# A change to a kernel

A Trainium2 kernel in raw Bass. Each change is traced through the code before it is run; then its result is given, and at the end why.

## The inputs

The reference program's inputs, by name, type and shape:

~~~text
x: float32 [4, 128, 512]
ctx_1024: float32 [4, 2048, 512]
_lenS2: int32 [4]
L0_xattn_Wq: float32 [512, 1024]
L0_xattn_Wk: float32 [512, 1024]
L0_xattn_Wv: float32 [512, 1024]
L0_xattn_Wo: float32 [1024, 512]
L0_xattn_q_norm_w: float32 [64]
L0_xattn_k_norm_w: float32 [64]
L0_attn_w_qkv: float32 [512, 3, 16, 64]
L0_attn_b_qkv: float32 [3, 16, 64]
L0_attn_w_out: float32 [16, 64, 512]
L0_attn_b_out: float32 [512]
L0_ffn_w_gate: float32 [1536, 512]
L0_ffn_w_up: float32 [1536, 512]
L0_ffn_w_down: float32 [512, 1536]
~~~

## The kernel

This version passes the check below. Parts that the changes do not touch are left out, as marked.

~~~python
from contextlib import ExitStack
import concourse.bass as bass
from concourse import mybir
F32 = mybir.dt.float32
F32R = mybir.dt.float32r
F16 = mybir.dt.float16
BF16 = mybir.dt.bfloat16
I32 = mybir.dt.int32
ALU = mybir.AluOpType
ACT = mybir.ActivationFunctionType
AX_X = mybir.AxisListType.X
ABSMAX = bass.bass_isa.ReduceOp.absmax
P = 128
B = 4
D = 512
KD = D // P
S = 2048
HEADS, HD = 16, 64
E = HEADS * HD
# ... lines 20 to 25 left out
GROUPS = HEADS // 2
# ... lines 27 to 29 left out
CTX_RAWS, KTS, VS, PROBS, PTS, QS = 4, 6, 11, 6, 3, 3
PIECES = 3 * 12
WGROUP = 4
# ... lines 33 to 38 left out
MIN_SCALE = 1e-12
ROUND = 1.5 * 2.0 ** 23
VW = HD + 1
FF = 1536
KF = FF // P
# ... lines 44 to 47 left out
C_UP, W_UP = 256.0, 8192.0
CW = 1.0 / (C_UP * W_UP)
Q_UP, K_UP, V_UP, P_UP = 32.0, 1024.0, 16.0, 4096.0
# ... lines 51 to 56 left out
def wait(eng, semaphore, value):
    if not isinstance(value, int) or value > 0:
        eng.wait_ge(semaphore, value)
def program(nc, x, ctx_t, lens, wq, wk, wv, wo, q_norm, k_norm, w_qkv, b_qkv, w_out, b_out,
            w_gate, w_up, w_down, out):
    with ExitStack() as whole:
        of_stage = [None, []]
        def sb(name, shape, dt, ctx=whole):
            return ctx.enter_context(nc.sbuf_tensor(name, shape, dt))
        def sems(ctx, names):
            handles = [nc.alloc_semaphore(n) for n in names.split()]
            if ctx is not of_stage[0]:
                of_stage[:] = [ctx, []]
                def give_back(held=of_stage[1]):
                    nc.clear_and_free_semaphores(held)
                    nc.all_engine_barrier()
                ctx.callback(give_back)
            of_stage[1].extend(handles)
            return handles
        pair = [whole.enter_context(nc.psum_tensor(f"pair{i}", [P, 4, 256], F32)) for i in range(3)]
        bank = [pair[i // 2][:, 2 * (i % 2):2 * (i % 2) + 2, :].rearrange("p a n -> p (a n)") for i in range(6)]
        bank += [whole.enter_context(nc.psum_tensor(f"bank{i}", [P, 512], F32)) for i in (6, 7)]
        resid = sb("resid", [P, B, D], F32)
        q_kept = nc.dram_tensor("q_kept", [B, HALVES, P, 2, HH, P], F16, kind="Internal").ap()
        w_kept = nc.dram_tensor("w_kept", [PIECES, P, 2 * D], F16, kind="Internal").ap()
        ident = sb("ident", [P, P], F32)
        ident16 = sb("ident16", [P, P], F16)
        half_neg = sb("half_neg", [P, 64], F32)
        side_kept = nc.dram_tensor("side_kept", [SIDES, P, 2 * D], F16, kind="Internal").ap()
        x_tops, bqk = sb("x_tops", [P, B], F32), sb("bqk", [P, HEADS], F32)
        raws = sb("raws", [P, CTX_RAWS * D], F32)
# ... lines 88 to 96 left out
        wt = [w_qkv_at[:, j // 8, j // 2 % 4, j % 2 * E:(j % 2 + 1) * E] if j < 16 else w_qkv_at[:, (j - 16) // 4, j % 4, 2 * E:3 * E]
              for j in range(2 * KF)]
        wt = [t.rearrange("p (a i) -> p a i", i=P) for t in wt]
        side_in = sems(whole, " ".join(f"side_in{i}" for i in range(DRAINED // 4)))
        ot_in = sems(whole, "ot_in0 ot_in1")
        xt_in = sems(whole, " ".join(f"xt_in{i}" for i in range(B)))
        wt_in = sems(whole, " ".join(f"wt_in{i}" for i in range(PIECES // WGROUP)))
        with ExitStack() as attn:
            ot = sb("ot", [P, B, 2, GROUPS, P], F16, attn)
            o_parts = [sb(f"o_parts{i}", [P, 2, P], F16, attn) for i in range(2)]
            prologue(nc, sems, sb, bank, locals())
# ... lines 108 to 115 stand in the diff
        wq_hi, wq_lo = (sb(n, [P, KD, E], F32R, c) for n in ("wq_hi", "wq_lo"))
        raw = [sb(f"w_raw{i}", [P, E], F32, c) for i in range(RAWS)]
# ... lines 118 to 121 left out
        xn = sb("xn", [P, B, D], F32, c)
        xt_hi, xt_lo = (sb(n, [P, KD, B * P], F32R, c) for n in ("xt_hi", "xt_lo"))
# ... lines 124 to 128 left out
        q_n, q_w = ([xn[:, 2 * j + i, :].rearrange("p (h d) -> p h d", h=HH) for i in range(2)] for j in range(2))
# ... lines 130 to 132 left out
        w_in = sems(c, " ".join(f"w_in{i}" for i in range(RAWS)))
        consts, stat, agg, v_eps, rs, x_n, x_tr, x_hi, x_lo = sems(
            c, "consts stat agg v_eps rs x_n x_tr x_hi x_lo")
        wh_done, wl_done, wnorm = sems(c, "wh_done wl_done wnorm")
        qp_done, sq_done, raw_done, ss_done, ms_done, rinv_done, qn_done, qw_done = sems(
# ... lines 138 to 142 left out
        block = c.enter_context(nc.Block())
# ... lines 144 to 154 left out
        def _(sp):
            for b in range(B):
                sp.dma_start(resid[:, b, :], g["x"][b]).then_inc(x_in, 16)
            for i, n in enumerate(("q_norm", "k_norm")):
                sp.dma_start(qk_norm[:, i, :], g[n].partition_broadcast(P)).then_inc(norm_in, 16)
            for j in range(3 * KD):
                wait(sp, wl_done, j - RAWS + 1)
                sp.dma_start(raw[j % RAWS][:, :], g[("wq", "wk", "wv")[j // KD]].rearrange(
                    "(k p) n -> p k n", p=P)[:, j % KD, :]).then_inc(w_in[j % RAWS], 16)
            for m in range(UNITS):
                sp.wait_ge(st_a, m + 1)
                sp.wait_ge(st_b, m + 1)
                sp.dma_start(g["q_kept"][unit(m)[0], unit(m)[1]], q_st[m % 2][:, :, :, :]).then_inc(q_out[m % 2], 16)
            for i in range(2):
                sp.wait_ge(q_out[i], 16 * UNITS // 2)
        @block.gpsimd
        def _(pool):
            nc.gpsimd.memset(ident[:, :], 0.0).then_inc(consts, 1)
            nc.gpsimd.memset(ident16[:, :], 0.0).then_inc(consts, 1)
            nc.gpsimd.memset(half_neg[:, :], -0.5).then_inc(consts, 1)
            pool.wait_ge(consts, 3)
            for t in (ident, ident16):
                nc.gpsimd.affine_select(out=t[:, :], in_=t[:, :], compare_op=ALU.not_equal, fill=1.0, base=0,
                                        pattern=[[-1, P]], channel_multiplier=1).then_inc(consts, 1)
            pool.wait_ge(agg, B)
            nc.gpsimd.tensor_scalar(var_eps[:, :], mean_var[:, :, 1], LN_EPS, None, ALU.add).then_inc(v_eps, 1)
            pool.wait_ge(v_eps, 1)
            nc.gpsimd.tensor_tensor(rstd[:, :], var_eps[:, :], half_neg[:, 0:B], ALU.pow).then_inc(rs, 1)
            pool.wait_ge(wnorm, 1)
            for n in range(UNITS + 1):
                if n < UNITS:
                    pool.wait_ge(ss_done, n + 1)
                    nc.gpsimd.tensor_scalar(q_ms[:, n, :], q_ss[:, n, :], 1.0 / HD, RMS_EPS, ALU.mult,
                                            ALU.add).then_inc(ms_done, 1)
                    pool.wait_ge(ms_done, n + 1)
                    nc.gpsimd.tensor_tensor(q_rinv[:, n, :], q_ms[:, n, :], half_neg[:, 0:HH],
                                            ALU.pow).then_inc(rinv_done, 1)
                if n >= 1:
                    m = n - 1
                    pool.wait_ge(qn_done, m + 1)
                    wait(pool, lo_done, m - 1)
                    nc.gpsimd.tensor_tensor(q_w[m % 2][:, :, :], q_n[m % 2][:, :, :],
                                            norm_w[:, :].unsqueeze(1).to_broadcast([P, HH, HD]),
                                            ALU.mult).then_inc(qw_done, 1)
        @block.tensor
        def _(pe):
            pe.wait_ge(consts, 5)
            for b in range(B):
                pe.wait_ge(x_n, b + 1)
                for k in range(KD):
                    mm = nc.tensor.transpose(bank[b][:, k * P:(k + 1) * P], xn[:, b, k * P:(k + 1) * P], ident[:, :])
                mm.then_inc(x_tr, 1)
            for n in range(UNITS + 3):
                if n < UNITS:
                    b, half, _ = unit(n)
                    pe.wait_ge(x_lo, min(n + 1, B))
                    wait(pe, raw_done, n - 3)
                    project(nc, bank[n % 4][:, :], [xt_hi[:, k, b * P:(b + 1) * P] for k in range(KD)],
                            [xt_lo[:, k, b * P:(b + 1) * P] for k in range(KD)],
                            [wq_hi[:, k, half * 512:(half + 1) * 512] for k in range(KD)],
                            [wq_lo[:, k, half * 512:(half + 1) * 512] for k in range(KD)],
                            (lambda k: pe.wait_ge(wl_done, k + 1)) if n == 0 else None).then_inc(qp_done, 1)
                if n >= 3:
                    m = n - 3
                    pe.wait_ge(lo_done, m + 1)
                    pe.wait_ge(hi2_done, m + 1)
                    wait(pe, st_a, m)
                    for h in range(HH):
                        mm = nc.tensor.transpose(t_a[:, h * P:(h + 1) * P],
                                                 stack[m % 2][:, h, 0:2, :].rearrange("p a d -> p (a d)"), ident16[:, :])
                    mm.then_inc(tr_a, 1)
                    wait(pe, st_b, m)
                    for h in range(HH):
                        mm = nc.tensor.transpose(t_b[:, h * P:(h + 1) * P],
                                                 stack[m % 2][:, h, 1:3, :].rearrange("p a d -> p (a d)"), ident16[:, :])
                    mm.then_inc(tr_b, 1)
# ... lines 231 to 326 left out
def project(nc, to, x_hi, x_lo, w_hi, w_lo, between=None):
    n = len(x_hi)
    for k in range(n):
        if between:
            between(k)
        nc.tensor.matmul(to, x_hi[k], w_hi[k], start=(k == 0), stop=False)
        nc.tensor.matmul(to, x_hi[k], w_lo[k], start=False, stop=False)
        mm = nc.tensor.matmul(to, x_lo[k], w_hi[k], start=False, stop=(k == n - 1))
    return mm
def cross_attention(nc, sems, sb, bank, g):
    with ExitStack() as c:
        half_neg, wkv_hi, wkv_lo, ctx_raw, ctx_hi, ctx_lo = (
            g[n] for n in ("half_neg", "wkv_hi", "wkv_lo", "ctx_raw", "ctx_hi", "ctx_lo"))
        resid, ot, xt, wo_at, w_qkv_at, side_kept, side_in, ot_in, xt_in, o_parts, bqk = (
            g[n] for n in ("resid", "ot", "xt", "wo_at", "w_qkv_at", "side_kept", "side_in", "ot_in", "xt_in", "o_parts", "bqk"))
# ... lines 342 to 369 left out
        NB = D // BLOCK
# ... lines 371 to 375 left out
        w_up = [sb(f"w_up{i}", [P, NB], F32, c) for i in range(2)]
        xn = [w_raw[i][:, :, :].rearrange("p a i -> p (a i)") for i in range(2)]
        xn_parts = w_parts
        rec_done, oh_done, ol_done, op_done, r_done, stat, agg, v_eps, rs, xn_done, xh_done, xl_done = sems(
            c, "o_rec_done o_high_done o_low_done op_done r_done ln1_stat ln1_agg ln1_v_eps ln1_rs xn_done xh_done xl_done")
# ... lines 381 to 392 left out
        lens_in, ready, lens_done, left_done, mask_done = sems(c, "lens_in ready lens_done left_done mask_done")
# ... lines 394 to 397 left out
        pt_in = sems(c, " ".join(f"pt_in{i}" for i in range(PTS)))
# ... lines 399 to 404 left out
        turned = [bank[4 + i][:, :].bitcast(F16) for i in range(2)]
        block = c.enter_context(nc.Block())
# ... lines 407 to 436 left out
        def side_rows(j):
# ... lines 438 to 442 left out
            return g["w_qkv"][k * P:(k + 1) * P, n * D:(n + 1) * D]
        def side_home(j):
# ... lines 445 to 447 left out
            return w_qkv_at[:, :, k, n * D:(n + 1) * D]
        def weight(lag, slot):
            b, at = divmod(slot - lag, 2 * CHUNKS * GROUPS)
            j, at = divmod(at - 2 * W_FIRST, 2 * W_EVERY)
            return W_BATCH * b + j if at == 0 and 0 <= j < W_BATCH and 0 <= b < B else None
# ... lines 453 to 459 stand in the diff
            sp.dma_start(lens_i[:, :], g["lens"].partition_broadcast(P)).then_inc(lens_in, 16)
            def load(j):
# ... lines 462 to 466 left out
            for t in range(2):
                sp.dma_start(bqk[:, :].rearrange("p (i t) -> p i t", t=2)[:, :, t],
                             g["b_qkv"][t * E:(t + 1) * E].rearrange("(i p) -> p i", p=P),
                             allow_slow_non_contiguous=True).then_inc(bqk_in[0], 16)
            for slot in range(-1, LAST):
                if (n := part(EXP_LAG + 1, slot)) is not None and n < PE_TURNS:
# ... lines 473 to 510 left out
                if (u := whole_unit(4, slot)) is not None:
                    sp.wait_ge(ol_done, u + 1)
# ... lines 513 to 748 left out
        def _(pe):
            for slot in range(LAST):
                d = slot // 2
                if d < PROJS:
# ... lines 753 to 762 left out
                    mm.then_inc(proj_done, 1)
                if (n := part(PV_LAG, slot)) is not None:
# ... lines 765 to 773 left out
                    to = o_new[:, h, :]
                    for t in range(TILES):
# ... lines 776 to 778 left out
                        mm = nc.tensor.matmul(to, lo, v_hi[at % VS][:, t, h, :], start=False,
                                              stop=(k == CHUNKS - 1 and t == TILES - 1))
                    mm.then_inc(pv_done, 1)
                if (n := part(SCORE_LAG, slot)) is not None:
# ... lines 783 to 788 left out
                    for i in range(2):
                        mm = nc.tensor.matmul(scores[:, :], q_st[u % QS][:, i, h, :],
                                              kt[at % KTS][:, h, :], start=(i == 0), stop=(i == 1))
                    mm.then_inc(s_done, 1)
                if (n := part(EXP_LAG + 2, slot)) is not None and n >= PE_TURNS:
# ... lines 794 to 798 left out
                    for i in range(2 * TILES):
                        mm = nc.tensor.transpose(turned[n % 2][:, i * P:(i + 1) * P],
                                                 p_parts[n % PTS][:, i // TILES, i % TILES * P:(i % TILES + 1) * P], ident16[:, :])
                    mm.then_inc(pt_turned, 1)
                for b in range(2):
# ... lines 804 to 812 left out
                    for k in range(first, first + 2):
                        hi, lo = (ot[:, b, i, k, :] for i in range(2))
                        nc.tensor.matmul(bank[b][:, :], hi, wo_at[:, 0, k, :], start=(k == 0), stop=False)
                        nc.tensor.matmul(bank[b][:, :], hi, wo_at[:, 1, k, :], start=False, stop=False)
# ... lines 817 to 847 stand in the diff
        NORMS = [("out", 2), ("out", 3)] + [("again", b) for b in range(B)]
        RING = ([("qk", 0, i) for i in range(2)] + [("out", 2)] + [("qk", 0, i) for i in range(2, 7)] + [("out", 3)]
# ... lines 850 to 852 left out
        at = {key: n for n, key in enumerate(RING)}
        split_no = {key: sum(k[0] in ("qk", "v") for k in RING[:n + 1]) for n, key in enumerate(RING)}
        xn2 = raws[:, :].rearrange("p (b n) -> p b n", b=B)
        qk_hi, qk_lo = (sb(n, [P, HEADS, B * P], F16, c) for n in ("qk_hi", "qk_lo"))
        v_hi, v_lo = (sb(n, [P, B, HEADS, VW], F16, c) for n in ("att_v_hi", "att_v_lo"))
        probs = [sb(f"att_probs{i}", [P, 4, P], F32, c) for i in range(4)]
        p_parts = [sb(f"att_parts{i}", [P, 2, 4 * P], F16, c) for i in range(3)]
        pt = [sb(f"att_pt{i}", [P, 8, P], F16, c) for i in range(3)]
# ... lines 861 to 863 left out
        xn = [sb(f"att_xn{i}", [P, D], F32, c) for i in range(2)]
# ... lines 865 to 876 left out
        bv_in, b_out_in, bv_hi_done, bv_lo_done, ready, zeroed, b_added = sems(
            c, "bv_in b_out_in bv_hi_done bv_lo_done att_ready zeroed b_added")
        w_out_in = sems(c, "w_out_in0 w_out_in1")
        pt_in = sems(c, " ".join(f"att_pt_in{i}" for i in range(3)))
        ots_in = sems(c, "ots_in0 ots_in1")
        s_done, max_done, neg_done, exp_done, ph_done, pl_done, pv_done = sems(
            c, "att_s att_max_done att_neg att_exp att_ph att_pl att_pv")
        rec_done, o_done, oh_done, ol_done = sems(c, "att_rec_done att_o att_oh att_ol")
        stat, agg, v_eps, rs, xn_done, xh_done, xl_done, top_done = sems(
# ... lines 886 to 888 left out
        block = c.enter_context(nc.Block())
# ... lines 890 to 1001 left out
        def _(pe):
# ... lines 1003 to 1019 left out
            def values(b, n):
# ... lines 1021 to 1033 left out
                mm.then_inc(ring_done, 1)
            def out_projected(key, parts, weights):
                to = placed(key)
                for k in range(GROUPS):
# ... lines 1038 to 1040 left out
                    mm = nc.tensor.matmul(to[:, :], lo, weights[:, 0, k, :], start=False, stop=(k == GROUPS - 1))
                mm.then_inc(ring_done, 1)
# ... lines 1043 to 1052 left out
            def scored(b):
                pe.wait_ge(ring_free, at["qk", b // 2, 15] + 1)
                s = slice(b * P, (b + 1) * P)
                for i in range(GROUPS):
                    if i % 4 == 0:
                        for a in range(2):
                            j = 2 * (i // 4) + a
                            wait(pe, exp_done, 4 * (4 * (b - 1) + j + 1))
                            nc.tensor.matmul(score_bank(j)[:, :], less[:, :], beyond[:, :, :].rearrange("p h k -> p (h k)"),
                                             start=True, stop=False)
                    for q, k in ((qk_hi, qk_hi), (qk_hi, qk_lo), (qk_lo, qk_hi)):
                        for a in range(2):
                            rows = slice(HD * a, HD * (a + 1))
                            mm = nc.tensor.matmul(score_bank(2 * (i // 4) + a)[:, i % 4 * P:(i % 4 + 1) * P], q[rows, 2 * i, s],
                                                  k[rows, 2 * i + 1, s], start=False, stop=(i % 4 == 3 and q is qk_lo))
                    if i % 4 == 3:
                        mm.then_inc(s_done, 1)
            def valued(n):
# ... lines 1071 to 1075 left out
                for i in range(4):
                    h = 8 * (j // 2) + 2 * i + j % 2
                    hi, lo, to = pt[n % 3][:, i, :], pt[n % 3][:, 4 + i, :], pv[:, j % 2, i, :]
                    nc.tensor.matmul(to, hi, v_hi[:, b, h, :], start=True, stop=False)
# ... lines 1080 to 1085 stand in the diff
                if i == 7:
                    out(3)
                queries_keys(0, i)
# ... lines 1089 to 1092 left out
            for i in range(16):
                if i in (2, 5, 9, 12):
                    n = 2 * (2, 5, 9, 12).index(i)
# ... lines 1096 to 1108 left out
            valued(10)
            valued(11)
# ... lines 1111 to 1118 stand in the diff
                key, s = ("qk", half, i), slice(half * HALF, (half + 1) * HALF)
                act.wait_ge(ring_done, at[key] + 1)
                nc.scalar.activation(qk_hi[:, i, s], bank_of(key)[:, 0:HALF], ACT.Identity, bias=bqk[:, i:i + 1]).then_inc(ring_hi, 1)
            def high_v(b, n):
                key = ("v", b, n)
                act.wait_ge(ring_done, at[key] + 1)
                nc.scalar.activation(v_hi[:, b, 8 * n:8 * n + 8, 0:HD], bank_of(key)[:, :].rearrange("p (h e) -> p h e", h=8),
                                     ACT.Copy).then_inc(ring_hi, 1)
            def x_high(m):
                act.wait_ge(xn_done, m + 1)
                nc.scalar.activation(xn_parts[m][:, 0, :], xn[m][:, :], ACT.Copy).then_inc(xh_done, 1)
            def powers(n):
                act.wait_ge(neg_done, n + 1)
                wait(act, pl_done, n - 3)
                for i in range(4):
                    nc.scalar.activation(probs[n % 4][:, i, :], score_bank(n % 4)[:, i * P:(i + 1) * P], ACT.Exp, scale=SCALE,
                                         bias=neg_max[n % 2][:, i:i + 1]).then_inc(exp_done, 1)
                act.wait_ge(exp_done, 4 * (n + 1))
                wait(act, pt_in[n % 3], 16 * (n // 3))
                nc.scalar.activation(p_parts[n % 3][:, 0, :], probs[n % 4][:, :, :].rearrange("p h k -> p (h k)"),
                                     ACT.Copy).then_inc(ph_done, 1)
            def o_high(n):
                act.wait_ge(o_done, n + 1)
                wait(act, ots_in[n % 2], 16 * (n // 2))
                nc.scalar.activation(o_parts[n % 2][:, 0, :], o_n[n % 2][:, :, :].rearrange("p h e -> p (h e)"),
                                     ACT.Copy).then_inc(oh_done, 1)
            act.wait_ge(bv_in, 16)
            nc.scalar.activation(bv_hi[0:1, :], bv_row[0:1, :], ACT.Copy, scale=W2_UP).then_inc(bv_hi_done, 1)
            act.wait_ge(ready, 5)
# ... lines 1148 to 1184 left out
        def _(dve):
# ... lines 1186 to 1227 left out
            def divided(n):
# ... lines 1229 to 1233 left out
                nc.vector.tensor_tensor(o_n[n % 2][:, :, :].rearrange("p (h a) e -> p a h e", a=2), pv[:, :, :, 0:HD],
                                        rec[n % 2][:, :, :].unsqueeze(3).to_broadcast([P, 2, 4, HD]), ALU.mult).then_inc(o_done, 1)
            dve.wait_ge(bv_hi_done, 1)
            nc.vector.scalar_tensor_tensor(bv_lo[0:1, :], bv_row[0:1, :], W2_UP, bv_hi[0:1, :], ALU.mult,
                                           ALU.subtract).then_inc(bv_lo_done, 1)
# ... lines 1239 to 1287 left out
            summed(("again", 3))
            normed(("again", 3))
# ... lines 1290 to 1494 stand in the diff
                pe.wait_ge(ol_done, k + 1)
# ... lines 1496 to 1506 stand in the diff
    import concourse.bacc as _bacc
    from concourse import mybir as _mybir
# ... lines 1509 to 1512 left out
    laid = {
# ... lines 1514 to 1518 left out
        "w_qkv": whole("L0_attn_w_qkv").reshape(D, 3 * E), "b_qkv": whole("L0_attn_b_qkv").reshape(3 * E),
# ... lines 1520 to 1530 left out
~~~

## The check

Each version is built for the chip and then run in the instruction-level simulator with its race detector on. The run must end, and the outputs must be finite and agree with the reference within bounds. A version can fail by a data race, a semaphore race, a deadlock, NaN or inf, wrong values, a read of memory that it has not written, or a refusal by the build. The simulator fills memory that was never written with NaN and refuses most reads of bytes that still belong to an earlier tile.

## Change 1, to the kernel above

~~~diff
--- before.py
+++ after.py
@@ -108,8 +108,7 @@
             cross_attention(nc, sems, sb, bank, locals())
             self_attention(nc, sems, sb, bank, locals())
         wd = sb("wd", [P, KF // KD, 2, KD, KD, P], F16)
-        ffn_xn = raws[:, :].rearrange("p (b n) -> p b n", b=B)
-        feed_forward(nc, sems, sb, bank, locals(), ffn_xn, x_tops, out)
+        feed_forward(nc, sems, sb, bank, locals(), out)
 def prologue(nc, sems, sb, bank, g):
     with ExitStack() as c:
         resid, ident, ident16, half_neg = g["resid"], g["ident"], g["ident16"], g["half_neg"]
@@ -453,7 +452,7 @@
         def weight_rows(j):
             i, k = divmod(j, KF)
             if i < 2:
-                return (g["w_up"], g["w_gate"])[i][k * P:(k + 1) * P, :]
+                return (g["w_gate"], g["w_up"])[i][k * P:(k + 1) * P, :]
             return g["w_down"][k // (KF // KD) * P:(k // (KF // KD) + 1) * P, k % (KF // KD) * D:(k % (KF // KD) + 1) * D]
         @block.sync
         def _(sp):
@@ -817,31 +816,9 @@
                         mm = nc.tensor.matmul(bank[b][:, :], lo, wo_at[:, 0, k, :], start=False, stop=(k == GROUPS - 1))
                     if first + 2 == GROUPS:
                         mm.then_inc(op_done, 1)
-def turn_rows(nc, sems, sb, c, tag, rows, rows_done, ident, banks, kind=F32R):
-    xt_hi, xt_lo = (sb(tag + n, [P, KD, B * P], kind, c) for n in ("_xt_hi", "_xt_lo"))
-    as_f32 = (lambda t: t.bitcast(F32)) if kind == F32R else (lambda t: t)
-    x_tr, x_hi, x_lo = sems(c, " ".join(tag + n for n in ("_x_tr", "_x_hi", "_x_lo")))
-    def tensor(pe):
-        for b in range(B):
-            if rows_done is not None:
-                pe.wait_ge(rows_done, b + 1)
-            for k in range(KD):
-                mm = nc.tensor.transpose(banks[b][:, k * P:(k + 1) * P], rows[:, b, k * P:(k + 1) * P], ident[:, :])
-            mm.then_inc(x_tr, 1)
-    def scalar(act):
-        for b in range(B):
-            act.wait_ge(x_tr, b + 1)
-            nc.scalar.activation(xt_hi[:, :, b * P:(b + 1) * P], banks[b][:, :].rearrange("p (k q) -> p k q", k=KD),
-                                 ACT.Copy).then_inc(x_hi, 1)
-    def vector(dve):
-        for b in range(B):
-            dve.wait_ge(x_hi, b + 1)
-            nc.vector.tensor_tensor(xt_lo[:, :, b * P:(b + 1) * P], banks[b][:, :].rearrange("p (k q) -> p k q", k=KD),
-                                    as_f32(xt_hi[:, :, b * P:(b + 1) * P]), ALU.subtract).then_inc(x_lo, 1)
-    return xt_hi, xt_lo, tensor, scalar, vector, x_lo
 def self_attention(nc, sems, sb, bank, g):
     with ExitStack() as c:
-        resid, half_neg, x_tops, bqk = (g[n] for n in ("resid", "half_neg", "x_tops", "bqk"))
+        resid, half_neg, x_tops, bqk, ident = (g[n] for n in ("resid", "half_neg", "x_tops", "bqk", "ident"))
         xt, ot, w, w_out_at, raws = (g[n] for n in ("xt", "ot", "w_qkv_at", "wo_at", "raws"))
         side_in, side_kept, ot_in, xt_in, wt_in = (g[n] for n in ("side_in", "side_kept", "ot_in", "xt_in", "wt_in"))
         HALF = 2 * P
@@ -1080,6 +1057,11 @@
                     nc.tensor.matmul(to, hi, v_lo[:, b, h, :], start=False, stop=False)
                     mm = nc.tensor.matmul(to, lo, v_hi[:, b, h, :], start=False, stop=True)
                 mm.then_inc(pv_done, 1)
+            def rows_turned(b):
+                pe.wait_ge(exp_done, 16 * B)
+                pe.wait_ge(xn_done, 2 + b + 1)
+                for k in range(KD):
+                    nc.tensor.transpose(bank[2 + k][:, b * P:(b + 1) * P], xn2[:, b, k * P:(k + 1) * P], ident[:, :])
             for i in range(16):
                 if i == 2:
                     out(2)
@@ -1111,8 +1093,12 @@
             again(1)
             for n in range(12, 16):
                 valued(n)
+            rows_turned(0)
             again(2)
+            rows_turned(1)
             again(3)
+            rows_turned(2)
+            rows_turned(3)
         @block.scalar
         def _(act):
             def high_qk(half, i):
@@ -1290,205 +1276,95 @@
 def bank_pair(pair):
     return pair[:, :, :].rearrange("p (a t) n -> p a (t n)", a=2)[:, :, 0:4 * VW].rearrange("p a (h v) -> p a h v", v=VW)
 QMAX = 32767.0
-def feed_forward(nc, sems, sb, bank, g, xn, x_tops, out):
+def feed_forward(nc, sems, sb, bank, g, out):
     I16, U16 = mybir.dt.int16, mybir.dt.uint16
+    UNIT = 1.0 / 65536.0
+    X, GATE, ACTED, UP, PRODUCT = range(5)
+    UP_ACT, UP_POOL = (5, 7, 9, 11), (1, 2, 3, 4, 6, 8, 10)
     with ExitStack() as c:
-        resid, ident = g["resid"], g["ident"]
+        resid, ident, x_tops, wt, wd, wt_in = (g[n] for n in ("resid", "ident", "x_tops", "wt", "wd", "wt_in"))
+        y = g["raws"][:, :].rearrange("p (b n) -> p b n", b=B)
         up_raw = sb("up_raw", [P, KF, B * P], F32, c)
         gate_raw = sb("gate_raw", [P, KF, B * P], F32, c)
-        top2 = sb("top2", [P, 2], F32, c)
-        x_scale = sb("x_scale", [P, 1], F32, c)
-        ffn_in(nc, sems, sb, bank, g, xn, x_tops, up_raw, gate_raw, top2, x_scale)
-        ffn_out(nc, sems, sb, bank, g, up_raw, gate_raw, top2, x_scale, out)
-def scale_of(nc, dve, top, times, to, inverse, tmp, done, at):
-    nc.vector.tensor_scalar(tmp, top, times, 1.0 / QMAX, ALU.mult, ALU.mult).then_inc(done, 1)
-    dve.wait_ge(done, at + 1)
-    nc.vector.tensor_scalar(to, tmp, MIN_SCALE, None, ALU.max).then_inc(done, 1)
-    dve.wait_ge(done, at + 2)
-    nc.vector.reciprocal(inverse, to).then_inc(done, 1)
-    dve.wait_ge(done, at + 3)
-    return at + 3
-def ffn_in(nc, sems, sb, bank, g, xn, x_tops, up_raw, gate_raw, top2, x_scale):
-    I16 = mybir.dt.int16
-    PAIRS = 2 * KF
-    with ExitStack() as c:
-        ident, wt, wt_in = g["ident"], g["wt"], g["wt_in"]
-        x_top, x_gtop, x_tmp, x_inv = (sb(n, [P, 1], F32, c) for n in ("x_top", "x_gtop", "x_tmp", "x_inv"))
-        xi = sb("xi", [P, B, D], I16, c)
-        xf = sb("xf", [P, B, D], F32, c)
-        rows_done, top_done, all_done, sc_done, xi_done = sems(c, "rows_done top_done all_done sc_done xi_done")
-        xt_hi, xt_lo, turn_pe, turn_act, turn_dve, x_lo = turn_rows(nc, sems, sb, c, "ffn", xf, rows_done, ident, bank, F16)
-        tops = sb("tops", [P, 2, KF], F32, c)
-        y_done, kept_done, tops_done, mine_done, both_done = sems(c, "ffn_y ffn_kept tops_done mine_done both_done")
-        top_mine = sb("top_mine", [P, 2], F32, c)
+        up_i, gate_i = (sb(n, [P, KF, B * P], I16, c) for n in ("up_i", "gate_i"))
+        xi = up_i
+        x_hi, x_lo = (sb(n, [P, KD, B * P], F16, c) for n in ("ffn_x_hi", "ffn_x_lo"))
+        sig = [sb(f"sig{i}", [P, B * P], F32, c) for i in range(2)]
+        sig_i = [sb(f"sig_i{i}", [P, B * P], U16, c) for i in range(2)]
+        o_hi = [sb(f"o_hi{i}", [P, B * P], F16, c) for i in range(3)]
+        o_lo = [sb(f"o_lo{i}", [P, B * P], F16, c) for i in range(3)]
+        ones_row = sb("ones_row", [P, P], F32, c)
+        tops = sb("tops", [P, 4, KF], F32, c)
+        mine, one, tq, scale, inv, raw_inv = (sb(n, [P, 5], F32, c) for n in ("mine", "one", "top_q", "f_scale", "f_inv", "f_raw_inv"))
+        y_scale = sb("y_scale", [P, 1], F32, c)
+        both = sb("both", [P, 1], F32, c)
+        ready, mine_done, tr_done, one_done, spread_done = sems(c, "f_ready mine_done f_tr one_done spread_done")
+        scale_done, inv_done, raw_done, tq_done, both_done, ysc_done = sems(
+            c, "f_scale_done f_inv_done f_raw_done tq_done both_done ysc_done")
+        xi_act, xi_dve, xh_done, x_done = sems(c, "xi_act xi_dve f_xh x_done")
+        y_done, kept_done, tops_done = sems(c, "f_y_done kept_done tops_done")
+        gate_done, sig_done, sigi_done, act_done, t3_done = sems(
+            c, "gate_done sig_done sigi_done act_done t3_done")
+        gi_done, up_act, up_dve, up_pool, prod_done, t4_done = sems(
+            c, "gi_done up_act up_dve up_pool prod_done t4_done")
+        oi_done, oh_done, ol_done, down_done, rows_done, sent = sems(c, "oi_done f_oh_done f_ol_done down_done rows_done sent")
+        turned, spread = bank[0], bank[1]
+        ring = (bank[6], bank[7], bank[2], bank[3])
+        down = (bank[4], bank[5], bank[2], bank[3])
         block = c.enter_context(nc.Block())
         @block.sync
         def _(sp):
             for j in range(2 * KF, PIECES):
                 n = j - 2 * KF
-                sp.dma_start(g["wd"][:, n % (KF // KD), :, :, n // (KF // KD), :].rearrange("p a k o -> p (a k) o"),
+                sp.dma_start(wd[:, n % (KF // KD), :, :, n // (KF // KD), :].rearrange("p a k o -> p (a k) o"),
                              g["w_kept"][j].rearrange("p (a i) -> p a i", i=P)).then_inc(wt_in[j // WGROUP], 16)
+            for b in range(B):
+                sp.wait_ge(rows_done, b + 1)
+                sp.dma_start(out[b], y[:, b, :]).then_inc(sent, 16)
+            sp.wait_ge(sent, 16 * B)
         @block.gpsimd
         def _(pool):
-            pool.wait_ge(top_done, 1)
-            nc.gpsimd.partition_all_reduce(x_gtop[:, :], x_top[:, :], P, ABSMAX).then_inc(all_done, 1)
-            pool.wait_ge(mine_done, 1)
-            nc.gpsimd.partition_all_reduce(top2[:, :], top_mine[:, :], P, ABSMAX).then_inc(both_done, 1)
-        @block.vector
-        def _(dve):
-            nc.vector.tensor_reduce(x_top[:, :], x_tops[:, :], AX_X, ALU.max).then_inc(top_done, 1)
-            dve.wait_ge(all_done, 1)
-            scale_of(nc, dve, x_gtop[:, :], 1.0, x_scale[:, :], x_inv[:, :], x_tmp[:, :], sc_done, 0)
-            for b in range(B):
-                nc.vector.tensor_scalar(xi[:, b, :], xn[:, b, :], x_inv[:, 0:1], None, ALU.mult).then_inc(xi_done, 1)
-            for b in range(B):
-                dve.wait_ge(xi_done, b + 1)
-                nc.vector.tensor_copy(xf[:, b, :], xi[:, b, :]).then_inc(rows_done, 1)
-            turn_dve(dve)
-            for m in range(PAIRS):
-                dve.wait_ge(kept_done, m + 1)
-                src = (up_raw, gate_raw)[m // KF][:, m % KF, :]
-                nc.vector.tensor_reduce(tops[:, m // KF, m % KF:m % KF + 1], src, AX_X, ALU.max,
-                                        apply_absolute_value=True).then_inc(tops_done, 1)
-            dve.wait_ge(tops_done, PAIRS)
-            nc.vector.tensor_reduce(top_mine[:, :], tops[:, :, :], AX_X, ALU.max).then_inc(mine_done, 1)
-        @block.scalar
-        def _(act):
-            turn_act(act)
-            for m in range(PAIRS):
-                act.wait_ge(y_done, m + 1)
-                nc.scalar.activation((up_raw, gate_raw)[m // KF][:, m % KF, :], bank[4 + m % 4][:, :],
-                                     ACT.Copy, scale=1.0 / W_UP).then_inc(kept_done, 1)
+            nc.gpsimd.memset(ones_row[:, :], 1.0).then_inc(ready, 1)
+            for k in range(KF):
+                pool.wait_ge(sig_done, k + 1)
+                wait(pool, act_done, k - 1)
+                nc.gpsimd.tensor_scalar(sig_i[k % 2][:, :], sig[k % 2][:, :], 65536.0, None, ALU.mult).then_inc(sigi_done, 1)
+            pool.wait_ge(raw_done, 3)
+            for k in UP_POOL:
+                nc.gpsimd.tensor_scalar(up_i[:, k, :], up_raw[:, k, :], raw_inv[:, UP:UP + 1], None, ALU.mult).then_inc(up_pool, 1)
         @block.tensor
         def _(pe):
-            turn_pe(pe)
-            pe.wait_ge(x_lo, B)
-            for m in range(PAIRS):
+            def tops_turned(i):
+                pe.wait_ge(mine_done, i + 1)
+                nc.tensor.transpose(turned[0:1, 0:P], mine[:, i:i + 1], ident[:, :]).then_inc(tr_done, 1)
+            def top_spread(i):
+                pe.wait_ge(one_done, i + 1)
+                nc.tensor.matmul(spread[:, i:i + 1], ones_row[0:1, :], one[0:1, i:i + 1], start=True, stop=True).then_inc(spread_done, 1)
+            def between(m, k):
+                if m == 0:
+                    pe.wait_ge(x_done, k + 1)
+                if (m, k) == (KF, 2):
+                    tops_turned(GATE)
+                if (m, k) == (KF + 1, 0):
+                    top_spread(GATE)
+                if (m, k) == (2 * KF - 1, 1):
+                    tops_turned(ACTED)
+                if (m, k) == (2 * KF - 1, 3):
+                    top_spread(ACTED)
+            tops_turned(X)
+            pe.wait_ge(ready, 1)
+            top_spread(X)
+            for m in range(2 * KF):
                 if m % WGROUP == 0:
                     pe.wait_ge(wt_in[m // WGROUP], 16 * WGROUP)
                 wait(pe, kept_done, m - 3)
-                project(nc, bank[4 + m % 4][:, :], [wt[m][:, k, :] for k in range(KD)],
-                        [wt[m][:, KD + k, :] for k in range(KD)], [xt_hi[:, k, :] for k in range(KD)],
-                        [xt_lo[:, k, :] for k in range(KD)]).then_inc(y_done, 1)
-def ffn_out(nc, sems, sb, bank, g, up_raw, gate_raw, top2, x_scale, out):
-    I16, U16 = mybir.dt.int16, mybir.dt.uint16
-    UNIT = 1.0 / 65536.0
-    with ExitStack() as c:
-        resid = g["resid"]
-        up_i, gate_i = (sb(n, [P, KF, B * P], I16, c) for n in ("up_i", "gate_i"))
-        sig = [sb(f"sig{i}", [P, B * P], F32, c) for i in range(2)]
-        sig_i = [sb(f"sig_i{i}", [P, B * P], U16, c) for i in range(2)]
-        o_hi = [sb(f"o_hi{i}", [P, B * P], F16, c) for i in range(3)]
-        o_lo = [sb(f"o_lo{i}", [P, B * P], F16, c) for i in range(3)]
-        y_scale = sb("y_scale", [P, 1], F32, c)
-        wd, wt_in = g["wd"], g["wt_in"]
-        y = sb("y_rows", [P, B, D], F32, c)
-        tmp2, scale2, inv2, raw_inv2 = (sb(n, [P, 2], F32, c) for n in ("tmp2", "scale2", "inv2", "raw_inv2"))
-        tops3, tops4 = (sb(n, [P, KF], F32, c) for n in ("tops3", "tops4"))
-        top3, gtop3, tmp3, scale3, inv3, raw_inv3 = (sb(n, [P, 1], F32, c) for n in
-                                                     ("top3", "gtop3", "tmp3", "scale3", "inv3", "raw_inv3"))
-        top4, gtop4, tmp4, scale4, inv4, raw_inv4, both_sc = (
-            sb(n, [P, 1], F32, c) for n in ("top4", "gtop4", "tmp4", "scale4", "inv4", "raw_inv4", "both_sc"))
-        pool_up_done, ysc_done = sems(c, "pool_up_done ysc_done")
-        sc_done, inv_done, up_done, gate_done, sig_done, sigi_done, act_done, t3_done, m3_done, g3_done = sems(
-            c, "o_sc o_inv up_done gate_done sig_done sigi_done act_done t3_done m3_done g3_done")
-        inv3_done, gi_done, prod_done, t4_done, m4_done, g4_done, inv4_done, oi_done, oh_done, ol_done, down_done, y_done, sent = sems(
-            c, "inv3_done gi_done prod_done t4_done m4_done g4_done inv4_done oi_done oh_done ol_done down_done y_done sent")
-        block = c.enter_context(nc.Block())
-        @block.sync
-        def _(sp):
-            for b in range(B):
-                sp.wait_ge(y_done, b + 1)
-                sp.dma_start(out[b], y[:, b, :]).then_inc(sent, 16)
-            sp.wait_ge(sent, 16 * B)
-        on_act = [k for k in range(KF) if k % 3 == 2]
-        @block.gpsimd
-        def _(pool):
-            pool.wait_ge(inv_done, 1)
-            for k in range(KF):
-                if k not in on_act:
-                    nc.gpsimd.tensor_scalar(up_i[:, k, :], up_raw[:, k, :], raw_inv2[:, 0:1], None,
-                                            ALU.mult).then_inc(pool_up_done, 1)
-            pool.wait_ge(m3_done, 1)
-            nc.gpsimd.partition_all_reduce(gtop3[:, :], top3[:, :], P, ABSMAX).then_inc(g3_done, 1)
-            pool.wait_ge(m4_done, 1)
-            nc.gpsimd.partition_all_reduce(gtop4[:, :], top4[:, :], P, ABSMAX).then_inc(g4_done, 1)
-        @block.vector
-        def _(dve):
-            at = scale_of(nc, dve, top2[:, :], x_scale[:, 0:1], scale2[:, :], inv2[:, :], tmp2[:, :], sc_done, 0)
-            nc.vector.tensor_scalar(raw_inv2[:, :], inv2[:, :], x_scale[:, 0:1], None, ALU.mult).then_inc(inv_done, 1)
-            def top_of_gate(k):
-                dve.wait_ge(act_done, k + 1)
-                nc.vector.tensor_reduce(tops3[:, k:k + 1], gate_raw[:, k, :], AX_X, ALU.max,
-                                        apply_absolute_value=True).then_inc(t3_done, 1)
-            for k in range(KF):
-                dve.wait_ge(sig_done, k + 1)
-                nc.vector.tensor_scalar(sig_i[k % 2][:, :], sig[k % 2][:, :], 65536.0, None, ALU.mult).then_inc(sigi_done, 1)
-                if k >= 1:
-                    top_of_gate(k - 1)
-                dve.wait_ge(sigi_done, k + 1)
-                nc.vector.scalar_tensor_tensor(gate_raw[:, k, :], gate_i[:, k, :], scale2[:, 1:2], sig_i[k % 2][:, :],
-                                               ALU.mult, ALU.mult).then_inc(act_done, 1)
-            top_of_gate(KF - 1)
-            dve.wait_ge(t3_done, KF)
-            nc.vector.tensor_reduce(top3[:, :], tops3[:, :], AX_X, ALU.max).then_inc(m3_done, 1)
-            dve.wait_ge(g3_done, 1)
-            at = scale_of(nc, dve, gtop3[:, :], UNIT, scale3[:, :], inv3[:, :], tmp3[:, :], sc_done, at)
-            nc.vector.tensor_scalar(raw_inv3[:, :], inv3[:, :], UNIT, None, ALU.mult).then_inc(inv3_done, 1)
-            dve.wait_ge(up_done, len(on_act))
-            dve.wait_ge(pool_up_done, KF - len(on_act))
-            def top_of_product(k):
-                dve.wait_ge(prod_done, k + 1)
-                nc.vector.tensor_reduce(tops4[:, k:k + 1], gate_raw[:, k, :], AX_X, ALU.max,
-                                        apply_absolute_value=True).then_inc(t4_done, 1)
-            for k in range(KF):
-                dve.wait_ge(gi_done, k + 1)
-                nc.vector.tensor_tensor(gate_raw[:, k, :], gate_i[:, k, :], up_i[:, k, :], ALU.mult).then_inc(prod_done, 1)
-                if k >= 1:
-                    top_of_product(k - 1)
-            top_of_product(KF - 1)
-            dve.wait_ge(t4_done, KF)
-            nc.vector.tensor_reduce(top4[:, :], tops4[:, :], AX_X, ALU.max).then_inc(m4_done, 1)
-            nc.vector.tensor_scalar(both_sc[:, :], scale3[:, :], scale2[:, 0:1], None, ALU.mult).then_inc(m4_done, 1)
-            dve.wait_ge(m4_done, 2)
-            dve.wait_ge(g4_done, 1)
-            at = scale_of(nc, dve, gtop4[:, :], both_sc[:, 0:1], scale4[:, :], inv4[:, :], tmp4[:, :], sc_done, at)
-            nc.vector.tensor_scalar(raw_inv4[:, :], inv4[:, :], both_sc[:, 0:1], None, ALU.mult).then_inc(inv4_done, 1)
-            nc.vector.tensor_scalar(y_scale[:, :], scale4[:, :], 1.0 / W_UP, None, ALU.mult).then_inc(ysc_done, 1)
-            for k in range(KF):
-                dve.wait_ge(oi_done, k + 1)
-                wait(dve, down_done, k - 2)
-                nc.vector.tensor_copy(o_hi[k % 3][:, :], up_i[:, k, :]).then_inc(oh_done, 1)
-                dve.wait_ge(oh_done, k + 1)
-                nc.vector.tensor_tensor(o_lo[k % 3][:, :], up_i[:, k, :], o_hi[k % 3][:, :],
-                                        ALU.subtract).then_inc(ol_done, 1)
-            dve.wait_ge(ysc_done, 1)
-            for b in range(B):
-                dve.wait_ge(down_done, KF + b)
-                nc.vector.scalar_tensor_tensor(y[:, b, :], bank[b][:, :], y_scale[:, 0:1], resid[:, b, :], ALU.mult,
-                                               ALU.add).then_inc(y_done, 1)
-        @block.scalar
-        def _(act):
-            act.wait_ge(inv_done, 1)
-            def gate_int(k):
-                nc.scalar.activation(gate_i[:, k, :], gate_raw[:, k, :], ACT.Copy, scale=raw_inv2[:, 1:2]).then_inc(gate_done, 1)
-            gate_int(0)
-            for k in range(KF):
-                if k + 1 < KF:
-                    gate_int(k + 1)
-                act.wait_ge(gate_done, k + 1)
-                wait(act, sigi_done, k - 1)
-                nc.scalar.activation(sig[k % 2][:, :], gate_i[:, k, :], ACT.Sigmoid, scale=scale2[:, 1:2]).then_inc(sig_done, 1)
-                if k in on_act:
-                    nc.scalar.activation(up_i[:, k, :], up_raw[:, k, :], ACT.Copy, scale=raw_inv2[:, 0:1]).then_inc(up_done, 1)
-            act.wait_ge(inv3_done, 1)
-            for k in range(KF):
-                nc.scalar.activation(gate_i[:, k, :], gate_raw[:, k, :], ACT.Copy, scale=raw_inv3[:, 0:1]).then_inc(gi_done, 1)
-            act.wait_ge(inv4_done, 1)
-            for k in range(KF):
-                nc.scalar.activation(up_i[:, k, :], gate_raw[:, k, :], ACT.Copy, scale=raw_inv4[:, 0:1]).then_inc(oi_done, 1)
-        @block.tensor
-        def _(pe):
+                project(nc, ring[m % 4][:, :], [wt[m][:, k, :] for k in range(KD)], [wt[m][:, KD + k, :] for k in range(KD)],
+                        [x_hi[:, k, :] for k in range(KD)], [x_lo[:, k, :] for k in range(KD)],
+                        lambda k, m=m: between(m, k)).then_inc(y_done, 1)
+            tops_turned(UP)
+            top_spread(UP)
+            tops_turned(PRODUCT)
+            top_spread(PRODUCT)
             for i in range(2 * KF // WGROUP, PIECES // WGROUP):
                 pe.wait_ge(wt_in[i], 16 * WGROUP)
             for k in range(KF):
@@ -1496,11 +1372,141 @@
                 for b in range(B):
                     at = slice(b * P, (b + 1) * P)
                     down_hi, down_lo = (wd[:, k // KD, part, k % KD, :, :] for part in range(2))
-                    nc.tensor.matmul(bank[b][:, :], o_hi[k % 3][:, at], down_hi, start=(k == 0), stop=False)
-                    nc.tensor.matmul(bank[b][:, :], o_hi[k % 3][:, at], down_lo, start=False, stop=False)
-                    mm = nc.tensor.matmul(bank[b][:, :], o_lo[k % 3][:, at], down_hi, start=False, stop=(k == KF - 1))
+                    nc.tensor.matmul(down[b][:, :], o_hi[k % 3][:, at], down_hi, start=(k == 0), stop=False)
+                    nc.tensor.matmul(down[b][:, :], o_hi[k % 3][:, at], down_lo, start=False, stop=False)
+                    mm = nc.tensor.matmul(down[b][:, :], o_lo[k % 3][:, at], down_hi, start=False, stop=(k == KF - 1))
                     if b == B - 1 or k == KF - 1:
                         mm.then_inc(down_done, 1)
+        @block.scalar
+        def _(act):
+            def kept(m):
+                act.wait_ge(y_done, m + 1)
+                nc.scalar.activation((gate_raw, up_raw)[m // KF][:, m % KF, :], ring[m % 4][:, :], ACT.Copy,
+                                     scale=1.0 / W_UP).then_inc(kept_done, 1)
+            def gate_int(k):
+                nc.scalar.activation(gate_i[:, k, :], gate_raw[:, k, :], ACT.Copy, scale=raw_inv[:, GATE:GATE + 1]).then_inc(gate_done, 1)
+            act.wait_ge(inv_done, X + 1)
+            for k in range(1, KD):
+                nc.scalar.activation(xi[:, k, :], bank[2 + k][:, :], ACT.Copy, scale=inv[:, X:X + 1]).then_inc(xi_act, 1)
+            for m in range(KF + 1):
+                kept(m)
+            act.wait_ge(raw_done, 1)
+            gate_int(0)
+            for k in range(KF):
+                if k + 1 < KF:
+                    gate_int(k + 1)
+                act.wait_ge(gate_done, k + 1)
+                wait(act, sigi_done, k - 1)
+                nc.scalar.activation(sig[k % 2][:, :], gate_i[:, k, :], ACT.Sigmoid, scale=scale[:, GATE:GATE + 1]).then_inc(sig_done, 1)
+                if k + 2 < KF:
+                    kept(KF + 1 + k)
+            kept(2 * KF - 1)
+            act.wait_ge(raw_done, 2)
+            for k in range(KF):
+                nc.scalar.activation(gate_i[:, k, :], gate_raw[:, k, :], ACT.Copy, scale=raw_inv[:, ACTED:ACTED + 1]).then_inc(gi_done, 1)
+                if k == UP_ACT[0]:
+                    act.wait_ge(raw_done, 3)
+                if k in UP_ACT:
+                    nc.scalar.activation(up_i[:, k, :], up_raw[:, k, :], ACT.Copy, scale=raw_inv[:, UP:UP + 1]).then_inc(up_act, 1)
+            act.wait_ge(raw_done, 4)
+            for k in range(KF):
+                nc.scalar.activation(up_i[:, k, :], gate_raw[:, k, :], ACT.Copy, scale=raw_inv[:, PRODUCT:PRODUCT + 1]).then_inc(oi_done, 1)
+        @block.vector
+        def _(dve):
+            def top_of_all(i):
+                dve.wait_ge(tr_done, i + 1)
+                nc.vector.tensor_reduce(one[0:1, i:i + 1], turned[0:1, 0:P], AX_X, ALU.max).then_inc(one_done, 1)
+                dve.wait_ge(spread_done, i + 1)
+            def scaled(i, times):
+                nc.vector.tensor_scalar(scale[:, i:i + 1], spread[:, i:i + 1], times, MIN_SCALE, ALU.mult, ALU.max).then_inc(scale_done, 1)
+                dve.wait_ge(scale_done, i + 1)
+                nc.vector.reciprocal(inv[:, i:i + 1], scale[:, i:i + 1]).then_inc(inv_done, 1)
+                dve.wait_ge(inv_done, i + 1)
+            def raw_inverse(i, times):
+                nc.vector.tensor_scalar(raw_inv[:, i:i + 1], inv[:, i:i + 1], times, None, ALU.mult).then_inc(raw_done, 1)
+            def top(to, src, done):
+                nc.vector.tensor_reduce(to, src, AX_X, ALU.max, apply_absolute_value=True).then_inc(done, 1)
+            nc.vector.tensor_reduce(mine[:, X:X + 1], x_tops[:, :], AX_X, ALU.max).then_inc(mine_done, 1)
+            top_of_all(X)
+            scaled(X, 1.0 / QMAX)
+            nc.vector.tensor_scalar(xi[:, 0, :], bank[2][:, :], inv[:, X:X + 1], None, ALU.mult).then_inc(xi_dve, 1)
+            for k in range(KD):
+                if k == 0:
+                    dve.wait_ge(xi_dve, 1)
+                else:
+                    dve.wait_ge(xi_act, k)
+                nc.vector.tensor_copy(x_hi[:, k, :], xi[:, k, :]).then_inc(xh_done, 1)
+                dve.wait_ge(xh_done, k + 1)
+                nc.vector.tensor_tensor(x_lo[:, k, :], xi[:, k, :], x_hi[:, k, :], ALU.subtract).then_inc(x_done, 1)
+            nc.vector.tensor_scalar(tq[:, 0:1], scale[:, X:X + 1], 1.0 / QMAX, None, ALU.mult).then_inc(tq_done, 1)
+            def top_of_raw(m):
+                dve.wait_ge(kept_done, m + 1)
+                top(tops[:, m // KF, m % KF:m % KF + 1], (gate_raw, up_raw)[m // KF][:, m % KF, :], tops_done)
+            for m in range(KF):
+                top_of_raw(m)
+            dve.wait_ge(tops_done, KF)
+            nc.vector.tensor_reduce(mine[:, GATE:GATE + 1], tops[:, 0, :], AX_X, ALU.max).then_inc(mine_done, 1)
+            dve.wait_ge(tq_done, 1)
+            top_of_all(GATE)
+            scaled(GATE, tq[:, 0:1])
+            raw_inverse(GATE, scale[:, X:X + 1])
+            for k in range(KF):
+                dve.wait_ge(sigi_done, k + 1)
+                nc.vector.scalar_tensor_tensor(gate_raw[:, k, :], gate_i[:, k, :], scale[:, GATE:GATE + 1], sig_i[k % 2][:, :],
+                                               ALU.mult, ALU.mult).then_inc(act_done, 1)
+                if k < KF - 1:
+                    top_of_raw(KF + k)
+                dve.wait_ge(act_done, k + 1)
+                top(tops[:, 2, k:k + 1], gate_raw[:, k, :], t3_done)
+            dve.wait_ge(t3_done, KF)
+            nc.vector.tensor_reduce(mine[:, ACTED:ACTED + 1], tops[:, 2, :], AX_X, ALU.max).then_inc(mine_done, 1)
+            top_of_all(ACTED)
+            scaled(ACTED, UNIT / QMAX)
+            raw_inverse(ACTED, UNIT)
+            top_of_raw(2 * KF - 1)
+            dve.wait_ge(tops_done, 2 * KF)
+            nc.vector.tensor_reduce(mine[:, UP:UP + 1], tops[:, 1, :], AX_X, ALU.max).then_inc(mine_done, 1)
+            top_of_all(UP)
+            scaled(UP, tq[:, 0:1])
+            raw_inverse(UP, scale[:, X:X + 1])
+            nc.vector.tensor_scalar(both[:, :], scale[:, ACTED:ACTED + 1], scale[:, UP:UP + 1], None, ALU.mult).then_inc(both_done, 1)
+            dve.wait_ge(both_done, 1)
+            nc.vector.tensor_scalar(tq[:, 1:2], both[:, :], 1.0 / QMAX, None, ALU.mult).then_inc(tq_done, 1)
+            dve.wait_ge(raw_done, 3)
+            def top_of_product(k):
+                dve.wait_ge(prod_done, k + 1)
+                top(tops[:, 3, k:k + 1], gate_raw[:, k, :], t4_done)
+            for k in range(KF):
+                if k in UP_ACT:
+                    dve.wait_ge(up_act, UP_ACT.index(k) + 1)
+                elif k in UP_POOL:
+                    dve.wait_ge(up_pool, UP_POOL.index(k) + 1)
+                else:
+                    nc.vector.tensor_scalar(up_i[:, k, :], up_raw[:, k, :], raw_inv[:, UP:UP + 1], None, ALU.mult).then_inc(up_dve, 1)
+                    dve.wait_ge(up_dve, 1)
+                dve.wait_ge(gi_done, k + 1)
+                nc.vector.tensor_tensor(gate_raw[:, k, :], gate_i[:, k, :], up_i[:, k, :], ALU.mult).then_inc(prod_done, 1)
+                if k:
+                    top_of_product(k - 1)
+            top_of_product(KF - 1)
+            dve.wait_ge(t4_done, KF)
+            nc.vector.tensor_reduce(mine[:, PRODUCT:PRODUCT + 1], tops[:, 3, :], AX_X, ALU.max).then_inc(mine_done, 1)
+            dve.wait_ge(tq_done, 2)
+            top_of_all(PRODUCT)
+            scaled(PRODUCT, tq[:, 1:2])
+            raw_inverse(PRODUCT, both[:, 0:1])
+            nc.vector.tensor_scalar(y_scale[:, :], scale[:, PRODUCT:PRODUCT + 1], 1.0 / W_UP, None, ALU.mult).then_inc(ysc_done, 1)
+            for k in range(KF):
+                dve.wait_ge(oi_done, k + 1)
+                wait(dve, down_done, k - 2)
+                nc.vector.tensor_copy(o_hi[k % 3][:, :], up_i[:, k, :]).then_inc(oh_done, 1)
+                dve.wait_ge(oh_done, k + 1)
+                nc.vector.tensor_tensor(o_lo[k % 3][:, :], up_i[:, k, :], o_hi[k % 3][:, :], ALU.subtract).then_inc(ol_done, 1)
+            dve.wait_ge(ysc_done, 1)
+            for b in range(B):
+                dve.wait_ge(down_done, KF + b)
+                nc.vector.scalar_tensor_tensor(y[:, b, :], down[b][:, :], y_scale[:, 0:1], resid[:, b, :], ALU.mult,
+                                               ALU.add).then_inc(rows_done, 1)
 _OUTS = [((4, 128, 512), "float32")]
 def kernel(**inputs):
     import numpy as _np
~~~

### Trace

**Step 1: inventory, in diff order.**
- `program`: `ffn_xn` is gone; `feed_forward` now takes `(nc, sems, sb, bank, locals(), out)`.
- `weight_rows`: pieces 0..11 become `w_gate` and 12..23 `w_up`.
- `turn_rows` is deleted; `self_attention` also unpacks `ident`.
- `self_attention`, PE: new `rows_turned(b)`, reading `xn2` and writing `bank[2..5]`, called around `again(2)` and `again(3)`.
- `ffn_in`, `ffn_out` and `scale_of` become one stage. `xi` aliases `up_i` and `y` aliases `raws`. Banks are 0 `turned`, 1 `spread`, ring 6,7,2,3, down 4,5,2,3. There are 35 stage semaphores.
- Cross-partition maxima move from GpSimd to a PE transpose, a DVE reduce and a K=1 matmul. Sigmoid quantisation moves to GpSimd, and up quantisation is shared by three engines.

**Step 2: names and weight order.** `raws`, `wt`, `wd`, `wt_in`, `x_tops`, `resid` and `ident` are all locals of `program` before the call. Does any consumer keep the old up/gate order? `kept(m)` writes `(gate_raw, up_raw)[m // KF]`, and `top_of_raw` uses the same tuple. Both agree with `(g["w_gate"], g["w_up"])[i]`. No printed line still calls a deleted helper.

**Step 3: `rows_turned`, data and banks.** For b=1, k=2 it turns `xn2[:, 1, 256:384]` into `bank[4][:, 128:256]`, so bank 2+k holds features by 512 tokens. `powers` increments `exp_done` 4 times for each of 16 n, total 64, matching `16 * B`. Every exp read of a score bank is therefore finished, and the max reads precede those through `neg_done`. Could a `pv` pair or an `again` result share banks 2..5? The definitions of `score_bank`, `pv` and `placed` are left out, so this cannot be settled from the print. The exp wait fits four score banks at 2..5, with `pv` and the ring elsewhere.

**Step 4: `rows_turned`, waiting.** `NORMS` puts ("again", b) at index 2+b, so `xn_done` of 3+b is the right count. `rows_turned(0)` precedes `again(2)` on PE. A cycle would need DVE to want `again(2)` before norming row 0. `again(0)` and `again(1)` are already issued; the DVE order is shown only at its end, `summed(("again", 3))` then `normed(("again", 3))`. That end shows no lag of two, and none is visible elsewhere. The transposes carry no increment, but the next stage's `tr_done` sits on a later PE instruction. The Trainium skill's tensor-engine page states that matmuls complete in program order, so `tr_done` covers them.

**Step 5: X scale and quantisation.** DVE writes `mine[:, 0]`, giving `mine_done` 1. PE transposes [128,1] into `turned[0:1, 0:128]`, and DVE reduces it to `one[0:1, 0:1]`. PE waits `ready` and `one_done` 1, then multiplies `ones_row[0:1,:]` by it, giving [128,1] in bank 1. All are legal fp32 operands starting at partition 0. `scaled` reads one PSUM tensor plus immediates. ACT waits `inv_done` 1 and reads banks 3,4,5; DVE reads bank 2. PE meanwhile can write only bank 6, and m=0 is gated by `x_done` k+1. Does bank 2 get overwritten at m=2 too early? m=0 at k=3 needs `x_done` 4, which needs `xi_act` 3, so every read is over.

**Step 6: shared small banks.** Does `start=True` in column 1 of bank 1 damage column 0? The PSUM page says `first_mm` clears bits, not data, and nothing accumulates there. Column 0 has already been read. Turn i+1 in bank 0 waits `mine_done` i+2, which DVE issues after its wait on `spread_done` i+1; that matmul waited for `one_done` i+1, so the old row has been read.

**Step 7: ring and gate loop.** At m=4 PE returns to bank 6 after `kept_done` 1. At m=12, k=2, `tops_turned(GATE)` waits `mine_done` 2, which needs `kept_done` 12 and so `y_done` 12, supplied by m=11. ACT's `kept(12)` then needs m=12 finished, which does not depend on `kept(12)`. At m=13, k=0 the spread needs `one_done` 2, which DVE gives after `tr_done` 2.
ACT k=0: `gate_int(1)`, sigmoid, `kept(13)`. DVE k=0 takes `top_of_raw(12)`, from `kept(12)`, already issued. At k=5 DVE wants `kept(17)`, issued in ACT's k=4. At k=9 ACT does `kept(22)`; at k=10 DVE reads 22. PE at m=22 needs only `kept_done` 19.
m=23: `tops_turned(ACTED)` at k=1 needs the gate loop finished, hence kept up to 22, not 23. `kept(23)` follows the spread at k=3, and DVE asks for row 23 only after raw inverse 2. There is no cycle.

**Step 8: slots in that loop.** `sig[k%2]`: ACT k=2 waits `sigi_done` 1, meaning slot 0 was read by Pool. `sig_i[k%2]`: Pool k=2 waits `act_done` 1. Overwriting `gate_raw[:, k]` follows `gate_int(k)` through `gate_done`, `sig_done`, `sigi_done`. `nc.gpsimd.tensor_scalar` from fp32 SBUF to U16 SBUF touches no PSUM. A sigmoid rounding to 65536 would exceed U16, but the removed DVE line had the same range; the skill does not say how GpSimd treats the excess.

**Step 9: ACTED, UP, PRODUCT.** `raw_done` runs GATE 1, ACTED 2, UP 3, PRODUCT 4, all incremented by DVE. ACT's gi loop waits for 2, and at k=5 for 3, which needs kept 23, issued before that loop. The sets {5,7,9,11}, {1,2,3,4,6,8,10} and {0} cover all 12 columns. DVE at k=6 waits `up_pool` index 4+1=5, correct. Does an `up_i` write collide with `xi`? `raw_done` 3 follows all DVE reads of `xi`. Rewriting `up_i` by ACT waits `raw_done` 4, after all products. The formulas agree with the removed ones: x scale over QMAX, UNIT over QMAX, both over QMAX.

**Step 10: down projection.** Pieces 24..35 use `wt_in[6..8]`, each reaching 64. Banks 2 and 3 last held m=22 and 23, read before `mine_done` 4. Slot k%3 at k=3 waits `down_done` 1. Final counts 12..15 match `KF + b`. `y` in `raws` was last read by `rows_turned`, ordered by `tr_done`. The final wait is 64 for four stores.

**Step 11: space.** Against the old `ffn_out`, the 8192-byte `y_rows` leaves and `x_hi` plus `x_lo` bring 8192; `ones_row` adds 512, and the small tiles change little. Growth is under 1 KiB, and the total cannot be formed from the print.

**Step 12: weighing.** Every printed edge closes. The riskiest new access is `rows_turned` writing `bank[2 + k]` while attention ends; `pe.wait_ge(exp_done, 16 * B)` closes it for score reads, with the allocation of other users unseen. A bank conflict there would be the first fault if any exists. The forecast is a pass.

Verdict before the run: it passes the check (chance of passing: 81 in 100).

### Result

The version passed the check. It also gave the right result on a Trainium2 chip.

## Why change 1 passed

A near version deadlocked:

~~~text
DeadlockException: Deadlock detected!
simulate(): machine quiescent with 53 timeline(s) still parked — deadlock:
  core 0 I-24438: parked on SemWait { wait: SyncWait { sync_type: semaphore, id: 156, ant_name: Some("rows_done"), wait_mode: sem_ge_imm, wait_value: Some(1), wait_reg: None }, receive_overhead_ns: 0 }
  core 0 I-24481: parked on SemWait { wait: SyncWait { sync_type: semaphore, id: 142, ant_name: Some("sig_done"), wait_mode: sem_ge_imm, wait_value: Some(12), wait_reg: None }, receive_overhead_ns: 8 }
[cut]
~~~

From that version to this one:

~~~diff
--- before.py
+++ after.py
@@ -1399,6 +1399,7 @@
                 wait(act, sigi_done, k - 1)
                 nc.scalar.activation(sig[k % 2][:, :], gate_i[:, k, :], ACT.Sigmoid, scale=scale[:, GATE:GATE + 1]).then_inc(sig_done, 1)
-                if k + 1 < KF:
+                if k + 2 < KF:
                     kept(KF + 1 + k)
+            kept(2 * KF - 1)
             act.wait_ge(raw_done, 2)
             for k in range(KF):
~~~

The place that the near version broke is the ScalarE gate loop against the maximum that TensorE takes inside its last projection. At m=23, `between` calls `tops_turned(ACTED)` before k=1, so TensorE waits `mine_done` 3 with `y_done` still at 23. DVE gives that count only after `t3_done` 12, which needs `act_done` 12, `sigi_done` 12 and so `sig_done` 12: the sigmoid of k=11.

Here `if k + 2 < KF:` stops the loop's copies at `kept(22)` (k=9), and `kept(2 * KF - 1)` follows the loop. The twelfth sigmoid is thus issued before ScalarE waits `y_done` 24.

In the near version `if k + 1 < KF:` also called `kept(23)` at k=10. ScalarE then waited `y_done` 24 ahead of that sigmoid, which closes the cycle ScalarE, TensorE, DVE, Pool. The message fits: I-24481 is parked on `sig_done` 12, which only Pool's k=11 trip awaits, and I-24438 on `rows_done` 1, the first output store downstream. The ScalarE, TensorE and DVE waits are not among the printed entries, so those three links come from the code. The deciding rule is the order of a stream: an engine's stream stops at a wait, so nothing written after it in that stream can help to satisfy that wait.

The trace in hindsight. The forecast was right. Step 7 decided it: "hence kept up to 22, not 23", with `kept(23)` issued after the loop, is the very order the near version lacked. Its counts hold on recount: `kept(17)` at k=4, `kept(22)` at k=9, `kept_done` 19 for m=22. Steps 3 and 4 rested on left-out lines, namely the bank placement and the DVE order before its printed end; the pass settles both for the simulator, and the correct chip run shows no failure there. Step 12 named another access as the riskiest, while the near run broke at the place step 7 had closed. Step 8's doubt about a sigmoid rounding to 65536 stays open: nothing printed shows whether an input of the run reached it.

To carry over. When a cross-engine maximum is taken in the middle of the last projection, check that the engine draining that projection has first issued everything the maximum depends on. Run the last two trips of the drain loop by hand, since one trip in its bound decides it here.
